# A change to a kernel

A Trainium2 kernel in Tile for eight cores. Each change is traced through the code before it is run; then its result is given, and at the end why.

## The inputs

From the reference program:

~~~python
kernel_name = 'mk_vit_tower_d1_tok_img768_r4_a7be16'
~~~

The reference program's inputs, by name, type and shape, before any split over the cores:

~~~text
x: bfloat16 [64, 3, 224, 224]
L0_tok_ln1_g: bfloat16 [768]
L0_tok_ln1_b: bfloat16 [768]
L0_tok_W: bfloat16 [768, 192]
L0_tok_b: bfloat16 [192]
L0_tok_ln2_g: bfloat16 [192]
L0_tok_ln2_b: bfloat16 [192]
L0_attn_w_qkv: bfloat16 [576, 192]
L0_attn_b_qkv: bfloat16 [576]
L0_attn_w_proj: bfloat16 [192, 192]
L0_attn_b_proj: bfloat16 [192]
L0_ffn_ln1_g: bfloat16 [192]
L0_ffn_ln1_b: bfloat16 [192]
L0_ffn_in_w: bfloat16 [576, 192]
L0_ffn_in_b: bfloat16 [576]
L0_ffn_out_w: bfloat16 [192, 192]
L0_ffn_out_b: bfloat16 [192]
L0_ffn_mlp_w1: bfloat16 [192, 768]
L0_ffn_mlp_b1: bfloat16 [768]
L0_ffn_mlp_w2: bfloat16 [768, 192]
L0_ffn_mlp_b2: bfloat16 [192]
L0_ffn_ln2_g: bfloat16 [192]
L0_ffn_ln2_b: bfloat16 [192]
L0_ffn_gate_w: bfloat16 [4, 192]
L0_ffn_gate_b: bfloat16 [4]
L0_ffn_exp_w1: bfloat16 [4, 192, 768]
L0_ffn_exp_b1: bfloat16 [4, 768]
L0_ffn_exp_w2: bfloat16 [4, 768, 192]
L0_ffn_exp_b2: bfloat16 [4, 192]
~~~

## The kernel

This version passes the check below.

~~~python
from itertools import chain
from concourse import mybir
from concourse.masks import make_identity
F32 = mybir.dt.float32
BF = mybir.dt.bfloat16
ALU = mybir.AluOpType
ACTF = mybir.ActivationFunctionType
NG = 2
NT = 7
P = 112
D = 192
GC = NT * P
EPS = 1e-5
CHUNKS = ((0, 4), (4, 3))
def input_shard_spec():
    return {"x": (("core_a", "core_b", "hbm"), None, None, None)}
class Kern:
    def __init__(self, tc, ins, outs):
        self.tc, self.nc, self.ins, self.out = tc, tc.nc, ins, outs[0]
    def tile(self, shape, dt, name):
        return self.const.tile(shape, dt, name=name)
    def padded(self, shape, name, ones=False, eng=None):
        t = self.tile(shape, BF, name)
        flat = t[96:128].rearrange("p a b c -> p (a b c)" if len(shape) == 4 else "p a b -> p (a b)" if len(shape) == 3 else "p a b c d -> p (a b c d)")
        (eng or self.nc.vector).memset(flat.bitcast(F32), 0.0)
        if ones:
            flat = t[96:97, 1].rearrange("p a b -> p (a b)") if len(shape) == 4 else t[96:97, 1]
            (eng or self.nc.vector).memset(flat.bitcast(mybir.dt.uint32), 0x3F803F80)
        return t
    def mm(self, shape, dt, name):
        return self.pmm.tile(shape, dt, name=name, tag="mm")
    def load_x(self, g, X):
        for b in range(4):
            for wh in range(2):
                for c in range(3):
                    src = self.ins["x"][4 * g + b, c, :, wh * P:wh * P + P].rearrange("(h q) w -> h q w", q=16)
                    lo = 56 * wh + 14 * b
                    eng = self.nc.sync if g else (self.nc.sync, self.nc.scalar, self.nc.gpsimd)[c]
                    eng.dma_start(out=X[lo:lo + 14, g, c], in_=src)
    def row_bcast(self, name, n=P):
        t = self.tile([n, D], BF, name=f"bc_{name}")
        self.nc.gpsimd.dma_start(out=t[:], in_=self.ins[name][None, :].to_broadcast([n, D]))
        return t
    def setup_a(self):
        nc, ins = self.nc, self.ins
        self.wtg = self.hp.tile([128, 2, 6, D], BF, name="wtg", tag="hT")
        wt = self.wtg[:, 0]
        nc.scalar.dma_start(out=wt.rearrange("r (ph c) e -> r ph c e", ph=2),
                            in_=ins["L0_tok_W"][:, :].rearrange("(ph r c) e -> r ph c e", ph=2, c=3))
        self.g1 = self.tile([128, 6], BF, "g1")
        self.b1 = self.tile([128, 6], BF, "b1")
        for t, n in ((self.g1, "L0_tok_ln1_g"), (self.b1, "L0_tok_ln1_b")):
            nc.scalar.dma_start(out=t[:].rearrange("r (ph c) -> r ph c", ph=2),
                                in_=ins[n][:].rearrange("(ph r c) -> r ph c", ph=2, c=3))
        self.ident = self.tile([128, 128], BF, "ident")
        make_identity(nc, self.ident[:])
        self.ones = self.tile([128, 128], BF, "ones")
        nc.vector.memset(self.ones[:], 1.0)
        self.mhalf = self.tile([P, NT], F32, "mhalf")
        nc.vector.memset(self.mhalf[:], -0.5)
        self.eps = self.tile([P, 1], F32, "eps")
        nc.vector.memset(self.eps[:], EPS)
        junk = self.tile([P, 1], F32, "junk")
        nc.scalar.activation(out=junk[:], in_=self.eps[:], func=ACTF.Sqrt)
    def setup(self):
        nc, ins = self.nc, self.ins
        wt, wg, g1, b1 = self.wtg[:, 0], self.wtg[:, 1], self.g1, self.b1
        nc.vector.tensor_tensor(out=wg, in0=wt, in1=g1[:].unsqueeze(2).to_broadcast([128, 6, D]), op=ALU.mult)
        b1bc = self.work.tile([128, 6, P], BF, name="b1bc", tag="xk")
        nc.vector.tensor_copy(out=b1bc[:], in_=b1[:].unsqueeze(2).to_broadcast([128, 6, P]))
        ps = self.mm([128, 2, D], F32, "ps_c")
        for i in range(6):
            nc.tensor.matmul(ps[:, 0, :], lhsT=self.ones[:], rhs=wg[:, i, :], start=i == 0, stop=i == 5)
        for i in range(6):
            nc.tensor.matmul(ps[:P, 1, :], lhsT=b1bc[:, i, :], rhs=wt[:, i, :], start=i == 0, stop=i == 5)
        cs = self.tmp.tile([128, D], F32, name="cs")
        nc.scalar.mul(cs[:], ps[:, 0, :], 1.0 / 768)
        self.wc = self.tile([128, 6, D + 1], BF, "wc")
        nc.vector.tensor_tensor(out=self.wc[:, :, 0:D], in0=wg, in1=cs[:].unsqueeze(1).to_broadcast([128, 6, D]), op=ALU.subtract)
        nc.vector.memset(self.wc[:, :, D:D + 1], 1.0)
        tb = self.row_bcast("L0_tok_b")
        self.cbc = self.tile([P, D], F32, "cbc")
        nc.vector.tensor_tensor(out=self.cbc[:], in0=ps[:P, 1, :], in1=tb[:], op=ALU.add)
        self.g2 = self.row_bcast("L0_tok_ln2_g")
        self.b2 = self.row_bcast("L0_tok_ln2_b")
        self.turn = 0
        self.wqk = [self.padded([128, 2, 2, 12, 16], f"wqk{l}") for l in range(2)]
        self.wv = [self.padded([128, 2, 12, 16], f"wv{l}") for l in range(2)]
        self.wpt = [self.padded([128, 2, D], f"wpt{l}") for l in range(2)]
        self.xTs = [self.padded([128, 2, GC], f"xT{i}", True, None if i < 2 else nc.gpsimd) for i in range(3)]
        self.ks = [self.padded([128, 2, GC], f"k{i}", eng=nc.gpsimd if i == 0 else None) for i in range(2)]
        self.qm = [self.xp.tile([128, 2, 6, GC], BF, name="qm0", tag="X")]
        nc.gpsimd.memset(self.qm[0][:].rearrange("p a b c -> p (a b c)").bitcast(F32), 0.0)
        self.aTs = [self.padded([128, 2, NT * 2, 56], f"aT{i}", True, nc.gpsimd) for i in range(2)]
        self.gw = self.padded([128, 2, 4], "gw", eng=nc.gpsimd)
        self.w1 = self.padded([128, 2, 5, 768], "w1", eng=nc.gpsimd)
        self.tri = self.tile([P, NT, 4, 4], F32, "tri")
        nc.gpsimd.memset(self.tri[:], 0.0)
        for e in range(1, 4):
            nc.gpsimd.memset(self.tri[:, :, e, 0:e], 1.0)
    def setup_attn(self, l):
        nc, ins = self.nc, self.ins
        wq, bq, wp, bp = (("L0_attn_w_qkv", "L0_attn_b_qkv", "L0_attn_w_proj", "L0_attn_b_proj") if l == 1 else
                          ("L0_ffn_in_w", "L0_ffn_in_b", "L0_ffn_out_w", "L0_ffn_out_b"))
        stage = self.pp.tile([97, 2112], BF, name=f"stage{l}", tag="pt")
        nat = stage[:96, 0:1152].rearrange("r (a k) -> r a k", a=6)
        natp = stage[:96, 1152:1536].rearrange("r (a k) -> r a k", a=2)
        bt = stage[96:97, 1536:2112]
        nc.scalar.dma_start(out=nat, in_=ins[wq][:, :].rearrange("(a r) k -> r a k", r=96))
        nc.scalar.dma_start(out=natp, in_=ins[wp][:, :].rearrange("(a r) k -> r a k", r=96))
        nc.gpsimd.dma_start(out=bt, in_=ins[bq][None, :])
        wqk, wv, wpt = self.wqk[l - 1], self.wv[l - 1], self.wpt[l - 1]
        order = "k (d h) -> k h d" if l == 1 else "k (h d) -> k h d"
        for kk in range(2):
            ps = self.mm([96, 576], BF, "ps_w")
            for a in range(6):
                nc.tensor.transpose(ps[:, a * 96:(a + 1) * 96], nat[:, a, kk * 96:(kk + 1) * 96], self.ident[:96, :96])
            for s in range(3):
                src = ps[:, s * D:(s + 1) * D].rearrange(order, h=12)
                dst = wv[:96, kk] if s == 2 else wqk[:96, kk, s]
                nc.vector.tensor_copy(out=dst, in_=src)
        for s in range(3):
            src = bt[:, s * D:(s + 1) * D].rearrange(order, h=12)
            dst = wv[96:97, 1] if s == 2 else wqk[96:97, 1, s]
            nc.vector.tensor_copy(out=dst, in_=src)
        ps = self.mm([96, 2, D], BF, "ps_wp")
        for kk in range(2):
            for o in range(2):
                nc.tensor.transpose(ps[:, kk, o * 96:(o + 1) * 96], natp[:, o, kk * 96:(kk + 1) * 96], self.ident[:96, :96])
        nc.vector.tensor_copy(out=wpt[:96], in_=ps[:])
        nc.gpsimd.dma_start(out=wpt[96:97, 1, :], in_=ins[bp][None, :])
        return wqk, wv, wpt
    def setup_ffn(self):
        nc, ins = self.nc, self.ins
        w1 = self.w1
        w2 = self.tile([128, 5, 6, D], BF, "w2")
        for kk in range(2):
            nc.sync.dma_start(out=w1[:96, kk, 4, :], in_=ins["L0_ffn_mlp_w1"][kk * 96:(kk + 1) * 96, :])
            nc.sync.dma_start(out=w1[:96, kk, 0:4, :], in_=ins["L0_ffn_exp_w1"][:, kk * 96:(kk + 1) * 96, :].rearrange("e k h -> k e h"))
        nc.gpsimd.dma_start(out=w1[96:97, 1, 4, :], in_=ins["L0_ffn_mlp_b1"][None, :])
        nc.gpsimd.dma_start(out=w1[96:97, 1, 0:4, :], in_=ins["L0_ffn_exp_b1"][:, :][None, :, :])
        nc.sync.dma_start(out=w2[:, 4], in_=ins["L0_ffn_mlp_w2"][:, :].rearrange("(m r) e -> r m e", r=128))
        for e in range(4):
            nc.sync.dma_start(out=w2[:, e], in_=ins["L0_ffn_exp_w2"][e].rearrange("(m r) e -> r m e", r=128))
        self.w2 = w2
        gn = self.tile([4, D], BF, "gn")
        nc.gpsimd.dma_start(out=gn[:], in_=ins["L0_ffn_gate_w"][:, :])
        ps = self.mm([96, 2, 4], BF, "ps_g")
        for kk in range(2):
            nc.tensor.transpose(ps[:, kk, :], gn[:, kk * 96:(kk + 1) * 96], self.ident[:4, :4])
        nc.vector.tensor_copy(out=self.gw[:96], in_=ps[:])
        nc.gpsimd.dma_start(out=self.gw[96:97, 1, :], in_=ins["L0_ffn_gate_b"][None, :])
        self.eb2 = self.tile([4, D], BF, "eb2")
        nc.gpsimd.dma_start(out=self.eb2[:], in_=ins["L0_ffn_exp_b2"][:, :])
        self.mb2 = self.row_bcast("L0_ffn_mlp_b2")
        self.aff = {}
        for k in (1, 2):
            g = self.tile([96, 2, 2], BF, f"aff{k}")
            nc.gpsimd.dma_start(out=g[:, 0, :], in_=ins[f"L0_ffn_ln{k}_g"][:].rearrange("(a r) -> r a", r=96))
            nc.gpsimd.dma_start(out=g[:, 1, :], in_=ins[f"L0_ffn_ln{k}_b"][:].rearrange("(a r) -> r a", r=96))
            gf = self.tile([96, 2, 2], F32, f"afff{k}")
            nc.vector.tensor_copy(out=gf[:], in_=g[:])
            self.aff[k] = gf
    def rsqrt(self, out, var, eps, act=False):
        nc = self.nc
        if act:
            nc.scalar.activation(out=out, in_=var, func=ACTF.Sqrt, bias=self.eps[:])
            nc.vector.reciprocal(out=out, in_=out)
            return
        nc.gpsimd.tensor_scalar(out=out, in0=var, scalar1=eps, scalar2=None, op0=ALU.add)
        nc.gpsimd.tensor_tensor(out=out, in0=out, in1=self.mhalf[:, 0:out.shape[-1]], op=ALU.pow)
    def stats(self, src, t0, n, want_var=False, act=False):
        nc = self.nc
        st = self.work.tile([P, 4, 6], F32, name="st", tag="st")
        mv = self.work.tile([P, 4, 2], F32, name="mv", tag="mv", bufs=4)
        for i in range(n):
            nc.vector.bn_stats(out=st[:, i, :], in_=src[:, t0 + i, :])
            nc.vector.bn_aggr(out=mv[:, i, :], in_=st[:, i, :])
        rs = self.work.tile([P, 4], F32, name="rstd", tag="rstd", bufs=4)
        self.rsqrt(rs[:, 0:n], mv[:, 0:n, 1], EPS, act)
        return (mv[:, :, 0], rs) if not want_var else (mv[:, :, 0], rs, mv[:, :, 1])
    def apply(self, dst, d0, src, t0, n, mean, rstd, act=False):
        nc = self.nc
        if act:
            off = self.work.tile([P, 4], F32, name="off", tag="off")
            nc.vector.scalar_tensor_tensor(out=off[:, 0:n], in0=mean[:, 0:n], scalar=-1.0, in1=rstd[:, 0:n], op0=ALU.mult, op1=ALU.mult)
        for i in range(n):
            if act:
                nc.scalar.activation(out=dst[:, d0 + i, :], in_=src[:, t0 + i, :], func=ACTF.Identity, scale=rstd[:, i:i + 1], bias=off[:, i:i + 1])
            else:
                nc.vector.tensor_scalar(out=dst[:, d0 + i, :], in0=src[:, t0 + i, :], scalar1=mean[:, i:i + 1],
                                        scalar2=rstd[:, i:i + 1], op0=ALU.subtract, op1=ALU.mult)
    def new_xT(self):
        self.turn += 1
        return self.xTs[self.turn % 3]
    def flip(self, xT, src, s0, t0, n, aff=None, img=False):
        nc = self.nc
        for kk in range(2):
            ps = self.mm([96, 4 * P], BF, "psT")
            for i in range(n):
                nc.tensor.transpose(ps[:, i * P:(i + 1) * P], src[:, s0 + i, kk * 96:(kk + 1) * 96], self.ident[:P, :P])
            dst, sp = xT[:96, kk, t0 * P:(t0 + n) * P], ps[:, 0:n * P]
            if img:
                dst = xT[:96, kk, :].rearrange("k (b u h) -> k u b h", b=4, h=14)[:, 2 * t0:2 * (t0 + n)]
                sp = sp.rearrange("k (u b h) -> k u b h", b=4, h=14)
            if aff is None:
                nc.vector.tensor_copy(out=dst, in_=sp)
            else:
                nc.vector.tensor_scalar(out=dst, in0=sp, scalar1=aff[:, 0, kk:kk + 1], scalar2=aff[:, 1, kk:kk + 1],
                                        op0=ALU.mult, op1=ALU.add)
    def tok(self, g, X, h0):
        nc = self.nc
        act = g == 0
        ssq = self.tile([P, NT], F32, f"ssq{g}")
        y = self.big.tile([P, NT, D + 1], F32, name=f"yr{g}", tag="b1")
        for t0, n in CHUNKS:
            for t in range(t0, t0 + n):
                xs = self.work.tile([P, 768], BF, name="xs", tag="xs", bufs=3)
                nc.vector.tensor_copy(out=xs[:].rearrange("p (a w) -> p a w", w=16),
                                      in_=X[:, g, :, :, t * 16:(t + 1) * 16].rearrange("p c q w -> p (c q) w"))
                sq = self.work.tile([P, 768], BF, name="sq", tag="sq", bufs=1)
                nc.scalar.activation(out=sq[:], in_=xs[:], func=ACTF.Square, accum_out=ssq[:, t:t + 1])
                ps = self.mm([128, 6, P], BF, "psX")
                for ph in range(2):
                    for c in range(3):
                        nc.tensor.transpose(ps[:, ph * 3 + c, :], xs[:, c * 256 + ph * 128:c * 256 + (ph + 1) * 128], self.ident[:P, :P])
                xk = self.work.tile([128, 6, P], BF, name="xk", tag="xk")
                nc.vector.tensor_copy(out=xk[:], in_=ps[:])
                py = self.mm([128, 2, 256], F32, "py")
                for i in range(6):
                    nc.tensor.matmul(py[:P, 0, 0:D + 1], lhsT=xk[:, i, :], rhs=self.wc[:, i, :], start=i == 0, stop=i == 5)
                (nc.vector.tensor_copy if g else nc.scalar.copy)(out=y[:, t, :], in_=py[:P, 0, 0:D + 1])
                yield
            m = self.work.tile([P, NT], F32, name="m", tag="m")
            rs = self.work.tile([P, NT], F32, name="rs", tag="rs")
            sl = slice(t0, t0 + n)
            nc.vector.tensor_scalar(out=m[:, 0:n], in0=y[:, sl, D], scalar1=1.0 / 768, scalar2=None, op0=ALU.mult)
            nc.vector.tensor_tensor(out=m[:, 0:n], in0=m[:, 0:n], in1=m[:, 0:n], op=ALU.mult)
            nc.vector.scalar_tensor_tensor(out=rs[:, 0:n], in0=ssq[:, sl], scalar=1.0 / 768, in1=m[:, 0:n], op0=ALU.mult, op1=ALU.subtract)
            self.rsqrt(rs[:, 0:n], rs[:, 0:n], EPS, g == 0)
            for t in range(t0, t0 + n):
                nc.vector.scalar_tensor_tensor(out=y[:, t, 0:D], in0=y[:, t, 0:D], scalar=rs[:, t - t0:t - t0 + 1], in1=self.cbc[:], op0=ALU.mult, op1=ALU.add)
            yield
            z = self.work.tile([P, 4, D], BF, name="z", tag="z")
            mean, rs2 = self.stats(y[:, :, 0:D], t0, n, act=g == 0)
            yield
            self.apply(z, 0, y[:, :, 0:D], t0, n, mean, rs2, act)
            veng = nc.vector if act else nc.gpsimd
            bc = lambda v: v[:].unsqueeze(1).to_broadcast([P, n, D])
            veng.tensor_tensor(out=z[:, 0:n, :], in0=z[:, 0:n, :], in1=bc(self.g2), op=ALU.mult)
            veng.tensor_tensor(out=h0[:, sl, :], in0=z[:, 0:n, :], in1=bc(self.b2), op=ALU.add)
            yield
    def qkv(self, l, g, xT, W, s_):
        nc = self.nc
        wqk, wv, wpt = W
        q = self.qkp.tile([96, 2, GC], BF, name=f"q{l}{g}", tag="q")
        k = self.ks[g]
        qm = self.qm[g]
        for s in range(2):
            for m in range(2):
                for ip in range(2):
                    ps = self.mm([96, 392], F32, "psqk")
                    cols = slice(ip * 392, ip * 392 + 392)
                    for kk in range(2):
                        nc.tensor.matmul(ps[:], lhsT=wqk[:, kk, s].rearrange("k h d -> k (h d)")[:, m * 96:(m + 1) * 96],
                                         rhs=xT[:, kk, cols], start=kk == 0, stop=kk == 1)
                    if s and l == 1 and g == 0:
                        nc.scalar.copy(k[:96, m, cols], ps[:])
                    else:
                        nc.vector.tensor_copy(out=(k if s else q)[:96, m, cols], in_=ps[:])
                    yield
                if s == 0:
                    for i in range(6):
                        nc.sync.dma_start(out=qm[16 * i:16 * i + 16, m, i, :], in_=q[16 * i:16 * i + 16, m])
        v = self.qkp.tile([P, 4, 2, 12, 17], BF, name=f"v{l}{g}", tag="v")
        nc.gpsimd.memset(v[:, :, :, :, 16:17], 1.0)
        for b in range(4):
            ps = self.mm([P, 2, D], F32, "psv")
            for ch in range(2):
                for kk in range(2):
                    lhs = xT[:, kk, b * 196 + 84 * ch:b * 196 + 84 * ch + P]
                    nc.tensor.matmul(ps[:, ch, :], lhsT=lhs, rhs=wv[:, kk].rearrange("k h d -> k (h d)"), start=kk == 0, stop=kk == 1)
            nc.vector.tensor_copy(out=v[:, b, :, :, 0:16], in_=ps[:].rearrange("p c (h d) -> p c h d", d=16))
            yield
        s_.update(k=k, qm=qm, v=v, wpt=wpt)
    def core(self, g, s_):
        nc = self.nc
        k, qm, v = s_["k"], s_["qm"], s_["v"]
        aT = self.aTs[g]
        for b in range(4):
            po = self.ppo.tile([128, 2, 12, 17], F32, name="po", tag="po")
            for m in range(2):
                for pr in range(3):
                    S = self.psS.tile([128, 2, 512], F32, name="S", tag="S")
                    for ch in range(2):
                        nc.tensor.matmul(S[:P, ch, 0:392], lhsT=k[:, m, b * 196 + 84 * ch:b * 196 + 84 * ch + P],
                                         rhs=qm[:, m, 2 * pr:2 * pr + 2, b * 196:(b + 1) * 196], start=True, stop=True)
                    pt = self.pp.tile([P, 2, 392], BF, name="pt", tag="pt")
                    nc.scalar.activation(out=pt[:], in_=S[:P, :, 0:392], func=ACTF.Exp, scale=0.25)
                    for i in range(2):
                        h = 6 * m + 2 * pr + i
                        for qc in range(2):
                            for ch in range(2):
                                kn = 84 if ch == 0 else P
                                c0 = i * 196 + 68 * qc
                                nc.tensor.matmul(po[:, qc, h, :], lhsT=pt[:kn, ch, c0:c0 + 128], rhs=v[:kn, b, ch, h, :],
                                                 start=ch == 0, stop=ch == 1, skip_group_check=True)
                    yield
            rec = self.work.tile([128, 2, 12, 1], F32, name="rec", tag="rec")
            nc.vector.reciprocal(out=rec[:], in_=po[:, :, :, 16:17])
            at = self.work.tile([128, 2, 12, 16], BF, name="at", tag="at")
            nc.vector.tensor_tensor(out=at[:], in0=po[:, :, :, 0:16], in1=rec[:].to_broadcast([128, 2, 12, 16]), op=ALU.mult)
            pt = self.mm([96, 2, 2, 128], BF, "pat")
            for kk in range(2):
                for qc in range(2):
                    nc.tensor.transpose(pt[:, kk, qc, :], at[:, qc].rearrange("p h d -> p (h d)")[:, kk * 96:(kk + 1) * 96], self.ident[:])
            for qc, (u0, u1, c0) in enumerate(((0, 9, 0), (9, 14, 58))):
                nc.vector.tensor_copy(out=aT[:96, :, u0:u1, b * 14:(b + 1) * 14],
                                      in_=pt[:, :, qc, c0:c0 + 14 * (u1 - u0)].rearrange("k a (u h) -> k a u h", h=14))
    def add_proj(self, g, s_, res, out):
        nc = self.nc
        aT, wpt = self.aTs[g], s_["wpt"]
        for t0 in range(0, NT, 2):
            n = min(2, NT - t0)
            ps = self.mm([P, 2, D], F32, "psp")
            for i in range(n):
                t = t0 + i
                for kk in range(2):
                    nc.tensor.matmul(ps[:, i, :], lhsT=aT[:, kk, 2 * t:2 * t + 2, :].rearrange("k u p -> k (u p)"), rhs=wpt[:, kk, :], start=kk == 0, stop=kk == 1)
            nc.vector.tensor_tensor(out=out[:, t0:t0 + n, :], in0=ps[:, 0:n, :], in1=res[:, t0:t0 + n, :], op=ALU.add)
            yield
    def expert(self, e, xT, t0, n):
        nc = self.nc
        hT = self.hp.tile([128, 6, 4 * P], BF, name="hT", tag="hT")
        N = n * P
        for mp in range(3):
            S = self.psS.tile([128, 2, 512], F32, name="S", tag="S")
            for i in range(2):
                m = 2 * mp + i
                for kk in range(2):
                    nc.tensor.matmul(S[:, i, 0:N], lhsT=self.w1[:, kk, e, m * 128:(m + 1) * 128],
                                     rhs=xT[:, kk, t0 * P:t0 * P + N], start=kk == 0, stop=kk == 1)
            nc.scalar.activation(out=hT[:, 2 * mp:2 * mp + 2, 0:N], in_=S[:, :, 0:N], func=ACTF.Gelu)
        return hT
    def w2mm(self, e, hT, ps, i):
        for m in range(6):
            self.nc.tensor.matmul(ps, lhsT=hT[:, m, i * P:(i + 1) * P], rhs=self.w2[:, e, m, :], start=m == 0, stop=m == 5)
    def ffn_in(self, g, s_):
        nc = self.nc
        x1 = s_["x1"]
        s_["xT"] = xT = self.new_xT()
        for t0, n in CHUNKS:
            self.flip(xT, x1, t0, t0, n)
            yield
        s_["x1b"] = x1b = self.big.tile([P, NT, D], F32, name=f"x1b{g}", tag="b1")
        nc.gpsimd.tensor_tensor(out=x1b[:], in0=x1[:], in1=self.mb2[:].unsqueeze(1).to_broadcast([P, NT, D]), op=ALU.add)
        yield
    def mlp(self, g, s_):
        nc = self.nc
        xT, x2, h1 = s_["xT"], s_["x1b"], s_["h1"]
        xTe = s_["xTe"] = self.new_xT()
        xm = self.work.tile([P, NT, D], BF, name=f"xm{g}", tag="xn")
        hs, ms = [], []
        for t0, n in CHUNKS:
            hs.append(self.expert(4, xT, t0, n))
            yield
        for hT, (t0, n) in zip(hs, CHUNKS):
            for i in range(n):
                ps = self.mm([P, D], F32, "psm")
                self.w2mm(4, hT, ps[:], i)
                nc.vector.tensor_tensor(out=x2[:, t0 + i, :], in0=ps[:], in1=x2[:, t0 + i, :], op=ALU.add)
            ms.append(self.stats(x2, t0, n))
            yield
        for (mean, rs), (t0, n) in zip(ms, CHUNKS):
            self.apply(xm, t0, x2, t0, n, mean, rs)
            self.flip(xTe, xm, t0, t0, n, self.aff[2])
            yield
        nc.gpsimd.tensor_tensor(out=x2[:], in0=x2[:], in1=h1[:], op=ALU.add)
    def gate(self, g, s_):
        nc = self.nc
        xT, base, h1 = s_["xTe"], s_["x1b"], s_["h1"]
        pg = self.mm([P, NT, 4], F32, "pg")
        for t in range(NT):
            for kk in range(2):
                nc.tensor.matmul(pg[:, t, :], lhsT=xT[:, kk, t * P:(t + 1) * P], rhs=self.gw[:, kk, :], start=kk == 0, stop=kk == 1)
        W = lambda n, s: self.work.tile(s, F32, name=f"{n}{g}", tag=n)
        yield
        lg = W("lg", [P, NT, 4])
        nc.vector.tensor_copy(out=lg[:], in_=pg[:])
        sh = [P, NT, 4, 4]
        le, lo = lg[:].unsqueeze(3).to_broadcast(sh), lg[:].unsqueeze(2).to_broadcast(sh)
        c1, c2 = W("c1", sh), W("c2", sh)
        nc.vector.tensor_tensor(out=c1[:], in0=lo, in1=le, op=ALU.is_gt)
        nc.vector.tensor_tensor(out=c2[:], in0=lo, in1=le, op=ALU.is_equal)
        nc.vector.tensor_tensor(out=c2[:], in0=c2[:], in1=self.tri[:], op=ALU.mult)
        nc.vector.tensor_tensor(out=c1[:], in0=c1[:], in1=c2[:], op=ALU.add)
        sel, tmp, ss = W("sel", [P, NT, 4]), W("tmp", [P, NT, 4]), W("ss", [P, NT, 1])
        nc.vector.reduce_sum(out=sel[:].unsqueeze(3), in_=c1[:], axis=mybir.AxisListType.X)
        nc.vector.tensor_scalar(out=sel[:], in0=sel[:], scalar1=1.5, scalar2=None, op0=ALU.is_lt)
        nc.vector.tensor_tensor(out=tmp[:], in0=sel[:], in1=lg[:], op=ALU.mult)
        nc.vector.reduce_sum(out=ss[:], in_=tmp[:], axis=mybir.AxisListType.X)
        nc.vector.scalar_tensor_tensor(out=tmp[:], in0=ss[:].to_broadcast([P, NT, 4]), scalar=-0.5, in1=lg[:], op0=ALU.mult, op1=ALU.add)
        yield
        nc.scalar.activation(out=tmp[:], in_=tmp[:], func=ACTF.Tanh)
        nc.vector.tensor_scalar(out=tmp[:], in0=tmp[:], scalar1=0.5, scalar2=0.5, op0=ALU.mult, op1=ALU.add)
        gt = W("gt", [P, NT, 4])
        nc.vector.tensor_tensor(out=gt[:], in0=tmp[:], in1=sel[:], op=ALU.mult)
        gb = self.work.tile([P, NT, 4], BF, name=f"gb{g}", tag="gb")
        nc.vector.tensor_copy(out=gb[:], in_=gt[:])
        pgt = self.mm([4, GC], BF, "pgt")
        for t in range(NT):
            nc.tensor.transpose(pgt[:, t * P:(t + 1) * P], gb[:, t, :], self.ident[:P, :P])
        yield
        gT = self.work.tile([4, GC], BF, name=f"gT{g}", tag="gT")
        nc.vector.tensor_copy(out=gT[:], in_=pgt[:])
        for t0 in range(0, NT, 2):
            n = min(2, NT - t0)
            ps = self.mm([P, 2, D], F32, "psb")
            for i in range(n):
                nc.tensor.matmul(ps[:, i, :], lhsT=gT[:, (t0 + i) * P:(t0 + i + 1) * P], rhs=self.eb2[:], start=True, stop=True)
            nc.vector.tensor_tensor(out=base[:, t0:t0 + n, :], in0=ps[:, 0:n, :], in1=base[:, t0:t0 + n, :], op=ALU.add)
        s_["gt"] = gt
    def experts(self, g, s_):
        nc = self.nc
        xT, base, res = s_["xTe"], s_["x1b"], s_["h0"]
        def second(e, hT, t0, n):
            gt = s_["gt"]
            for i in range(n):
                ps = self.mm([P, D], F32, "pse")
                self.w2mm(e, hT, ps[:], i)
                t = t0 + i
                nc.vector.scalar_tensor_tensor(out=(res if e == 3 else base)[:, t, :], in0=ps[:], scalar=gt[:, t, e:e + 1],
                                               in1=base[:, t, :], op0=ALU.mult, op1=ALU.add)
        last = None
        for t0, n in CHUNKS:
            for e in range(4):
                hT = self.expert(e, xT, t0, n)
                if last:
                    second(*last)
                last = (e, hT, t0, n)
                yield
        second(*last)
    def share(self, g, res):
        nc, tc = self.nc, self.tc
        every = self.xp.tile([P, 8, NT * D], BF, name=f"every{g}", tag="X")
        with tc.collective(replica_groups=[list(range(8))], shared_outs=[every[:]], sems=1) as cc:
            (recv,) = cc.sems
            inc = cc.remote_dma_broadcast_einops(every[:], res[:].rearrange("p t e -> p (t e)"), remote_sem=recv, repeat="R p f -> S p R f")
            cc.wait_inc(recv, 16, acquire=[every[:]])
        for r in range(8):
            for wh in range(2):
                out = self.out[8 * r + 4 * g:8 * r + 4 * g + 4].rearrange("b (h w t) e -> w (b h) (t e)", w=2, t=NT)[wh]
                (nc.sync if wh == 0 else nc.scalar).dma_start(out=out, in_=every[56 * wh:56 * wh + 56, r])
    def run(self):
        nc, tc = self.nc, self.tc
        with (tc.sbuf_pool(name="const", bufs=1) as self.const, tc.sbuf_pool(name="xp", bufs=2) as self.xp,
              tc.sbuf_pool(name="work", bufs=2) as self.work, tc.sbuf_pool(name="tmp", bufs=1) as self.tmp, tc.sbuf_pool(name="big", bufs=2) as self.big, tc.sbuf_pool(name="xt", bufs=2) as self.xt,
              tc.sbuf_pool(name="qkp", bufs=2) as self.qkp, tc.sbuf_pool(name="pp", bufs=4) as self.pp,
              tc.sbuf_pool(name="hp", bufs=3) as self.hp,
              tc.psum_pool(name="psS", bufs=2) as self.psS, tc.psum_pool(name="pmm", bufs=2) as self.pmm,
              tc.psum_pool(name="ppo", bufs=2) as self.ppo):
            X = self.xp.tile([P, NG, 3, 16, P], BF, name="X", tag="X")
            self.setup_a()
            self.load_x(0, X)
            self.setup()
            W1 = self.setup_attn(1)
            self.load_x(1, X)
            st = [dict(h0=self.tile([P, NT, D], BF, f"h0_{g}"), h1=self.tile([P, NT, D], BF, f"h1_{g}")) for g in range(NG)]
            A, B = st
            def first(g):
                yield from self.tok(g, X, st[g]["h0"])
                if g == 1:
                    qm = self.xp.tile([128, 2, 6, GC], BF, name="qm1", tag="X")
                    nc.gpsimd.memset(qm[:].rearrange("p a b c -> p (a b c)").bitcast(F32), 0.0)
                    self.qm.append(qm)
                yield from self.prep1(g, st[g], W1)
            def second(g):
                yield from self.add_proj(g, st[g], st[g]["h0"], st[g]["h1"])
                yield from self.prep2(g, st[g], W2[0])
            def third(g):
                yield from self.add_proj(g, st[g], st[g]["x"], st[g]["x1"])
                yield from self.ffn_in(g, st[g])
            W2 = []
            def late():
                W2.append(self.setup_attn(2))
                self.setup_ffn()
                yield
            self.weave(first(0), None)
            self.weave(self.core(0, A), chain(first(1), late()), 1.5)
            self.weave(self.core(1, B), second(0), 1.3)
            self.weave(self.core(0, A), second(1), 1.3)
            self.weave(self.core(1, B), third(0), 0.5)
            def go(gen, n=1):
                for _ in range(n):
                    next(gen, None)
            mA, mB, gA, gB, eA = self.mlp(0, A), self.mlp(1, B), self.gate(0, A), self.gate(1, B), self.experts(0, A)
            go(mA, 2)
            self.weave(third(1), None)
            go(mA, 2)
            go(mB)
            go(mA)
            go(mB)
            go(mA, 2)
            go(gA)
            go(mB)
            go(gA)
            go(mB)
            go(eA)
            go(gA, 2)
            go(mB)
            go(eA)
            go(mB, 2)
            go(gB)
            go(eA)
            go(gB)
            go(eA)
            go(gB)
            go(eA)
            go(gB)
            self.weave(eA, None)
            self.share(0, A["h0"])
            self.weave(self.experts(1, B), None)
            self.share(1, B["h0"])
    def weave(self, main, side, ratio=0.0):
        due = 0.0
        for _ in main:
            due += ratio
            while side is not None and due >= 1.0:
                due -= 1.0
                next(side, None)
        for _ in side or ():
            pass
    def prep1(self, g, s_, W):
        h0 = s_["h0"]
        xn = self.work.tile([P, NT, D], BF, name=f"xa{g}", tag="xn")
        xT = self.new_xT()
        for t0, n in CHUNKS:
            mean, rs = self.stats(h0, t0, n, act=g == 0)
            yield
            self.apply(xn, t0, h0, t0, n, mean, rs, g == 0)
            self.flip(xT, xn, t0, t0, n, img=True)
            yield
        yield from self.qkv(1, g, xT, W, s_)
    def prep2(self, g, s_, W):
        nc = self.nc
        h1 = s_["h1"]
        s_["x"] = x = self.work.tile([P, NT, D], BF, name=f"x{g}", tag="x")
        s_["x1"] = self.work.tile([P, NT, D], BF, name=f"x1{g}", tag="x1")
        xn = self.work.tile([P, NT, D], BF, name=f"xb{g}", tag="xn")
        xT = self.new_xT()
        mv = s_["mv"] = self.work.tile([P, NT, 2], F32, name=f"mv2{g}", tag="mv2")
        for t0, n in CHUNKS:
            st = self.work.tile([P, 4, 6], F32, name="st", tag="st")
            for i in range(n):
                nc.vector.bn_stats(out=st[:, i, :], in_=h1[:, t0 + i, :])
                nc.vector.bn_aggr(out=mv[:, t0 + i, :], in_=st[:, i, :])
            r2 = self.work.tile([P, 4], F32, name=f"r2{g}", tag="r2")
            nc.gpsimd.tensor_scalar(out=r2[:, 0:n], in0=mv[:, t0:t0 + n, 1], scalar1=1.0 + EPS, scalar2=EPS * EPS, op0=ALU.mult, op1=ALU.add)
            nc.gpsimd.tensor_tensor(out=r2[:, 0:n], in0=r2[:, 0:n], in1=self.mhalf[:, 0:n], op=ALU.pow)
            yield
            self.apply(xn, t0, h1, t0, n, mv[:, t0:t0 + n, 0], r2)
            yield
            self.flip(xT, xn, t0, t0, n, self.aff[1], img=True)
            yield
        yield from self.qkv(2, g, xT, W, s_)
        rs = self.work.tile([P, NT], F32, name=f"rx{g}", tag="rx")
        self.rsqrt(rs[:], mv[:, :, 1], EPS)
        for t in range(NT):
            nc.gpsimd.tensor_scalar(out=x[:, t, :], in0=h1[:, t, :], scalar1=mv[:, t, 0:1], scalar2=rs[:, t:t + 1], op0=ALU.subtract, op1=ALU.mult)
        yield
def kernel(tc, ins, outs):
    Kern(tc, ins, outs).run()
~~~

## The check

Each version is built for the chip and then run in the instruction-level simulator with its race detector on. The run must end, and the outputs must be finite and agree with the reference within bounds. A version can fail by a data race, a semaphore race, a deadlock, NaN or inf, wrong values, a read of memory that it has not written, or a refusal by the build. The simulator fills memory that was never written with NaN and refuses most reads of bytes that still belong to an earlier tile. Tile gives a tile its slot at its first write; tiles of one tag take their slots in the order in which the code first writes them, while other ready work may be reordered; a deadlock over slots is found when the kernel is built.

## Change 1, to the kernel above

~~~diff
--- before.py
+++ after.py
@@ -185,7 +185,7 @@
             off = self.work.tile([P, 4], F32, name="off", tag="off")
             nc.vector.scalar_tensor_tensor(out=off[:, 0:n], in0=mean[:, 0:n], scalar=-1.0, in1=rstd[:, 0:n], op0=ALU.mult, op1=ALU.mult)
         for i in range(n):
-            if act:
+            if act and i % 2:
                 nc.scalar.activation(out=dst[:, d0 + i, :], in_=src[:, t0 + i, :], func=ACTF.Identity, scale=rstd[:, i:i + 1], bias=off[:, i:i + 1])
             else:
                 nc.vector.tensor_scalar(out=dst[:, d0 + i, :], in0=src[:, t0 + i, :], scalar1=mean[:, i:i + 1],
@@ -220,7 +220,7 @@
                                       in_=X[:, g, :, :, t * 16:(t + 1) * 16].rearrange("p c q w -> p (c q) w"))
                 sq = self.work.tile([P, 768], BF, name="sq", tag="sq", bufs=1)
                 nc.scalar.activation(out=sq[:], in_=xs[:], func=ACTF.Square, accum_out=ssq[:, t:t + 1])
-                ps = self.mm([128, 6, P], BF, "psX")
+                ps = self.psS.tile([128, 6, P], BF, name="psX", tag="S")
                 for ph in range(2):
                     for c in range(3):
                         nc.tensor.transpose(ps[:, ph * 3 + c, :], xs[:, c * 256 + ph * 128:c * 256 + (ph + 1) * 128], self.ident[:P, :P])
@@ -256,16 +256,17 @@
         q = self.qkp.tile([96, 2, GC], BF, name=f"q{l}{g}", tag="q")
         k = self.ks[g]
         qm = self.qm[g]
+        early = l == 1 and g == 0
         for s in range(2):
             for m in range(2):
                 for ip in range(2):
-                    ps = self.mm([96, 392], F32, "psqk")
+                    ps = self.psS.tile([96, 392], F32, name="psqk", tag="S") if early and ip else self.mm([96, 392], F32, "psqk")
                     cols = slice(ip * 392, ip * 392 + 392)
                     for kk in range(2):
                         nc.tensor.matmul(ps[:], lhsT=wqk[:, kk, s].rearrange("k h d -> k (h d)")[:, m * 96:(m + 1) * 96],
                                          rhs=xT[:, kk, cols], start=kk == 0, stop=kk == 1)
-                    if s and l == 1 and g == 0:
-                        nc.scalar.copy(k[:96, m, cols], ps[:])
+                    if early and (m + ip) % 2:
+                        nc.scalar.copy((k if s else q)[:96, m, cols], ps[:])
                     else:
                         nc.vector.tensor_copy(out=(k if s else q)[:96, m, cols], in_=ps[:])
                     yield
@@ -275,12 +276,12 @@
         v = self.qkp.tile([P, 4, 2, 12, 17], BF, name=f"v{l}{g}", tag="v")
         nc.gpsimd.memset(v[:, :, :, :, 16:17], 1.0)
         for b in range(4):
-            ps = self.mm([P, 2, D], F32, "psv")
+            ps = self.psS.tile([P, 2, D], F32, name="psv", tag="S") if early and b % 2 else self.mm([P, 2, D], F32, "psv")
             for ch in range(2):
                 for kk in range(2):
                     lhs = xT[:, kk, b * 196 + 84 * ch:b * 196 + 84 * ch + P]
                     nc.tensor.matmul(ps[:, ch, :], lhsT=lhs, rhs=wv[:, kk].rearrange("k h d -> k (h d)"), start=kk == 0, stop=kk == 1)
-            nc.vector.tensor_copy(out=v[:, b, :, :, 0:16], in_=ps[:].rearrange("p c (h d) -> p c h d", d=16))
+            (nc.scalar.copy if early and b % 2 else nc.vector.tensor_copy)(out=v[:, b, :, :, 0:16], in_=ps[:].rearrange("p c (h d) -> p c h d", d=16))
             yield
         s_.update(k=k, qm=qm, v=v, wpt=wpt)
     def core(self, g, s_):
@@ -485,8 +486,13 @@
                 W2.append(self.setup_attn(2))
                 self.setup_ffn()
                 yield
-            self.weave(first(0), None)
-            self.weave(self.core(0, A), chain(first(1), late()), 1.5)
+            f0, f1 = first(0), first(1)
+            for _ in range(10):
+                next(f0)
+            self.weave(f0, self.head(f1, 10), 0.6)
+            junk = self.tile([P, 1], F32, "junk2")
+            nc.scalar.activation(out=junk[:], in_=self.eps[:], func=ACTF.Exp)
+            self.weave(self.core(0, A), chain(f1, late()), 1.5)
             self.weave(self.core(1, B), second(0), 1.3)
             self.weave(self.core(0, A), second(1), 1.3)
             self.weave(self.core(1, B), third(0), 0.5)
@@ -521,6 +527,10 @@
             self.share(0, A["h0"])
             self.weave(self.experts(1, B), None)
             self.share(1, B["h0"])
+    def head(self, gen, n):
+        for _ in range(n):
+            next(gen)
+            yield
     def weave(self, main, side, ratio=0.0):
         due = 0.0
         for _ in main:
~~~

### Trace

1. The diff in order.
- `apply`: `if act:` becomes `if act and i % 2:`, so even rows of group 0 go to VectorE; `off` (work, bufs 2) is still written.
- `tok`: `psX` moves from `pmm` tag "mm" to `psS` tag "S", for both groups.
- `qkv`: new name `early`; odd `ip` takes `psqk` from "S"; the ScalarE copy now depends on `(m + ip) % 2` and may also write `q`.
- `qkv`, v part: odd `b` takes `psv` from "S" and copies on ScalarE.
- `run`: `f0` advances 10 steps, then is woven with 10 steps of `f1`; a new const tile `junk2` gets an Exp; `chain(f1, late())` takes the rest.
- `head`: a new generator limiting `next` calls.

2. `apply`, group 0. With n=4, rows 0 and 2 take `tensor_scalar` with `scalar1=mean`, `scalar2=rstd`, subtract then mult: (x-mean)*rstd. Rows 1 and 3 take Identity with `scale=rstd`, `bias=off`, where off = -mean*rstd. With n=3, only row 1 is on ScalarE. Is any column of `off` read unwritten? `off[:, 0:n]` is written whole and columns 1 and 3 lie inside it. Both formulas give the same value, and the VectorE form takes fp32 [P,1] scalars from `mv` and `rs`. Every dst row is still written once.

3. `psX` in "S". The slot is sized by `[128, 2, 512]` F32, 4096 bytes, two banks. `[128, 6, 112]` BF is 1344 bytes, inside the first bank. PSUM total: psS 2x2 banks, pmm 2x1, ppo 2x1 (2*12*17*4 = 1632 bytes), so 8 banks, as before. Each transpose writes an even run of 112 elements at a multiple of 224 bytes, so the paired 4-byte words that the Trainium skill's PSUM page describes for 2-byte transposes stay aligned. The only reader is `nc.vector.tensor_copy(out=xk[:], in_=ps[:])`, in the same step, so the slot is released with no later producer needed.

4. `psqk`. F32 392 columns are 1568 bytes, one bank. For `early`, trips (s,m,ip): (0,0,0) uses mm and VectorE; (0,0,1) uses S and ScalarE; (0,1,0) uses mm and ScalarE, since (1+0)%2=1; (0,1,1) uses S and VectorE; s=1 repeats the pattern. Does the new ScalarE write to `q` leave a half of `q` unwritten before the DMA `in_=q[16 * i:16 * i + 16, m]`? Both ip values write `q[:96, m, cols]` with cols 0:392 and 392:784 before the six DMAs, and Tile records the accesses of both engines. `ps[:]` of each shape matches the 96x392 destination. For l=2 or g=1 `early` is false, and every copy is VectorE from mm, as before.

5. `psv`. `[112, 2, 192]` F32 is 1536 bytes, one bank. ch=0 runs start, stop; then ch=1 starts in the same bank, clearing has_written bits. The ch=0 sum is already complete, and bits rather than data are cleared, as the skill's PSUM page has it. The ScalarE copy for b=1 and b=3 writes `v[:, b, :, :, 0:16]`: partition plus (2,12,16), steps 204, 17, 1. That is three free dims from PSUM fp32 to SBUF bf16, within a 4-D operand. The keywords `out=` and `in_=` are those that `nc.scalar.copy` already takes in `tok`. Column 16 comes from the gpsimd memset and is disjoint.

6. Counting yields. `tok`: chunk 0 gives 4+3=7, chunk 1 gives 3+3=6, total 13. `prep1` gives 4 and `qkv` 8+4=12. `f0` has 29. Ten `next(f0)` calls are safe and end after tile t=6. Nineteen remain; at ratio 0.6 that is about 11 side steps. `head` makes 10 `next(f1)` calls and then ends; the 11th gets the default None. If rounding made fewer, `for _ in side or ()` drains the rest. `f1` stops after its 10th yield, after t=6, so no StopIteration arises inside `head`.

7. Does interleaving break slots held across yields? yr0 and yr1 share "b1" with bufs 2: both live, two slots; the next user, `x1b0`, is much later. `mv` and `rstd` (bufs 4) live across one yield in each generator, at most two at once. `st`, `m`, `rs`, `off`, `z`, `xs`, `sq`, `xk` are written and read within one step; `z` is only created before a yield and gets its slot at its first write afterwards. `xa0` and `xa1` share "xn", bufs 2; `xa0` spans several steps, but `xa1` is not reached in `head`, since `prep1(1)` starts after yield 13. No cycle of slots appears.

8. The "S" slots in the overlap: `f0`'s `psqk`/`psv` and `f1`'s `psX` alternate, each with its evacuation in the same step. `core(0)` first writes S after `f0` is exhausted. After the head, `f1` has no `psX` left, and its `qkv` is not `early`, so `core` has S to itself.

9. Shared state. `new_xT`: `prep1(0)` takes turn 1, `prep1(1)` turn 2, same order as before. `qm1` shares tag "X" with X and qm0, bufs 2, so it needs X released. The last read of X is `f1`'s tile t=6, step 10, before the memset in code order. `self.qm.append` precedes `qkv(1, 1, ...)`. `load_x(1, X)` is emitted before either generator begins. `A` has k, qm, v, wpt when `core(0, A)` starts, because the weave exhausts `f0`.

10. `late` now comes at side step 20 instead of 30 of 36. Its `setup_attn(2)` writes `wqk[1]`, `wv[1]`, `wpt[1]`; `stage2` takes a "pt" slot and is read within the call. Its "mm" tiles are consumed on the spot. `W2[0]` and `self.aff` are ready before `second(0)`.

11. `junk2`: a distinct name in const, a [P,1] F32 output, input `eps` written in `setup_a`. Growth is a few bytes per partition. Exp there changes the active table; the ScalarE page says loads are normally placed before activations that need them, so later Square, Identity or Exp stays correct.

12. Weighing. No fault was found on any traced path. The riskiest new access is the ScalarE evacuation from "S" into `q` and `v` beside VectorE writes to the same tiles; it closes because the column or batch ranges are disjoint and both precede their readers under Tile's tracking. The interleaved `tok(1)` closes by the 10-step cut, before `prep1` and before `qm1`. The forecast is that the version passes.

Verdict before the run: it passes the check (chance of passing: 88 in 100).

### Result

The version passed the check.

## Why change 1 passed

A near version read memory that it had not written, or went out of bounds:

~~~text
concourse.bass_interp.WorkerFailure: Worker process crashed during simulation: 1 (exit code 1), 2 (exit code 1), 3 (exit code 1), 4 (exit code 1), 5 (exit code 1), 6 (exit code 1), 7 (exit code 1), 8 (exit code 1)
Worker 1 raised RuntimeError: Attempt to read data for sbuf tensor q10_662 (id: 104) accessed memory that's partially uninitialized
(The other workers' errors are in this exception's `raised`, and on stderr.)
~~~

From that version to this one:

~~~diff
--- before.py
+++ after.py
@@ -267,5 +267,5 @@
                                          rhs=xT[:, kk, cols], start=kk == 0, stop=kk == 1)
                     if early and (m + ip) % 2:
-                        nc.scalar.copy(k[:96, m, cols], ps[:])
+                        nc.scalar.copy((k if s else q)[:96, m, cols], ps[:])
                     else:
                         nc.vector.tensor_copy(out=(k if s else q)[:96, m, cols], in_=ps[:])
~~~

The change could most easily have broken where `qkv` for `early` splits evacuation between two engines. For s=0 the six DMAs per m read `q[16 * i:16 * i + 16, m]`, all 784 columns, so both halves of `q` must already be written.

The line that holds is `nc.scalar.copy((k if s else q)[:96, m, cols], ps[:])`: the ScalarE arm picks its destination as the VectorE arm does. Before the change the plain `k` was safe, because its guard `if s and l == 1 and g == 0` let only s=1 in.

The near version had the new guard `if early and (m + ip) % 2` with the old `k`. At s=0, (m, ip) = (0, 1) and (1, 0) then went to `k`. That left `q[:96, 0, 392:784]` and `q[:96, 1, 0:392]` unwritten, and the message names `q10_662` as "partially uninitialized", which fits q with l=1, g=0. The only reader of `q` in the code is the `nc.sync.dma_start` into `qm`; the message does not name the instruction. `k` was overwritten in full at s=1, so only `q` lacked data.

The rule, that most reads need every byte written under that name, comes from the check's text and the message.

On a chip. No chip run of this version is shown, and a pass in the simulator leaves that open.

The trace in hindsight. The forecast was right. Step 4 decided it: it ran (s, m, ip), asked whether a half of `q` stays unwritten and closed that with both column ranges, the very fault of the near version. Recounted and right: 8 PSUM banks, 13 + 4 + 12 = 29 yields, 19 left giving 11 side steps, `late` at step 20 instead of 30 of 36.

One detail in step 7 is false: "`sq`, `xk` are written and read within one step". `sq` is never read; only its accumulator output `ssq` is. The slot conclusion stands.

The pass settles, for the simulator, the slot and "S" tag doubts of steps 7 and 8. No step needed a left-out line.

To carry over. When a copy's guard is widened to more loop trips or another engine, check that its destination follows the same selection as the other arm, and that each buffer is fully written before its DMA reads it.
